# A change to a kernel

A Trainium2 kernel in raw Bass. Each change is traced through the code before it is run; then its result is given, and at the end why.

## The inputs

The reference program's inputs, by name, type and shape:

~~~text
L0_attn_a_X: float32 [8, 256, 128]
L0_attn_a_Wq: float32 [128, 256]
L0_attn_a_Wk: float32 [128, 256]
L0_attn_a_Wv: float32 [128, 256]
L0_attn_a_Wo: float32 [256, 128]
L0_attn_a_lambda_q1: float32 [16, 8]
L0_attn_a_lambda_k1: float32 [16, 8]
L0_attn_a_lambda_q2: float32 [16, 8]
L0_attn_a_lambda_k2: float32 [16, 8]
L0_attn_a_rms_scale: float32 [16]
L0_attn_b_Wq: float32 [128, 128]
L0_attn_b_Wk: float32 [128, 128]
L0_attn_b_Wv: float32 [128, 128]
L0_attn_b_Wo: float32 [128, 128]
L0_ffn_fc1_A: float32 [32, 128, 64]
L0_ffn_fc1_B: float32 [32, 64, 512]
L0_ffn_fc2_A: float32 [32, 512, 64]
L0_ffn_fc2_B: float32 [32, 64, 128]
L0_ffn_fc1_logits: float32 [32]
L0_ffn_fc2_logits: float32 [32]
~~~

## The kernel

This version passes the check below. Parts that the changes do not touch are left out, as marked.

~~~python
from contextlib import ExitStack
import numpy as np
import concourse.bass as bass
from concourse import mybir
F32 = mybir.dt.float32
BF16 = mybir.dt.bfloat16
I32 = mybir.dt.int32
ALU = mybir.AluOpType
ACT = mybir.ActivationFunctionType
AX = mybir.AxisListType.X
P = 128
SEQS, SEQ, D = 8, 256, 128
# ... lines 13 to 15 left out
HEADS, DH = 16, 8
DV = 2 * DH
# ... lines 18 to 27 left out
SCALE = float(1.0 / np.sqrt(DH))
# ... lines 29 to 36 left out
SROWS = TERMS * DH
# ... lines 38 to 54 left out
def hybrid_kernel(nc, X, Wq, Wk, Wv, Wo, lq1, lk1, lq2, lk2, rms_scale, bWq, bWk, bWv, bWo,
# ... lines 56 to 59 left out
    with ExitStack() as ctx:
        def sb(name, shape, dt=F32):
            return ctx.enter_context(nc.sbuf_tensor(name, shape, dt))
        def sem(name):
            return ctx.enter_context(nc.semaphore(name))
# ... lines 65 to 80 left out
        wqkv = sb("wqkv", [P, 3, 2 * D])
        wqk = sb("wqk", [P, 2, 2, P])
        wo_raw = sb("wo_raw", [P, 2, D])
        wo = sb("wo", [P, 2, D])
        rms_col = sb("rms_col", [P, 1])
        wb_raw = sb("wb_raw", [P, 4, D])
        wbT = sb("wbT", [P, 4, D])
        lam_in = sb("lam_in", [P, 4, HEADS * DH])
        lam_prod = sb("lam_prod", [P, 2, HEADS * DH])
        lam_sum = sb("lam_sum", [P, 2, HEADS])
        lam_exp = sb("lam_exp", [P, 2, HEADS])
        lam = sb("lam", [P, HEADS])
        logits = sb("logits", [P, 2, PRIMS])
        lg_negmax = sb("lg_negmax", [P, 2])
        lg_exp = sb("lg_exp", [P, 2, PRIMS])
        lg_sum = sb("lg_sum", [P, 2])
        lg_inv = sb("lg_inv", [P, 2])
        mix = sb("mix", [P, 2, PRIMS])
        mix_col = sb("mix_col", [P, 2, KR])
        w1 = sb("w1", [P, F])
        w2 = sb("w2", [P, FCH, D])
        values = sb("values", [P, TILES, HEADS, DV + 1])
        xn1 = sb("xn1", [P, 2, TPS, D])
        xnT1 = sb("xnT1", [P, 2, SEQ])
        qk_parts = sb("qk_parts_sb", [P, 2, 2, COMPS, SEQ], BF16)
        qk_rest = sb("qk_rest", [P, 2, 2, 512])
        a1T = sb("a1T", [P, KR, P])
        a2T = sb("a2T", [P, 4, F])
        stacks = sb("stacks", [P, 4, 2, HMAPS, SEQ], BF16)
        arena = sb("arena", [P, 20992])
        def carve(at, shape, dt=F32, parts=P):
            n = int(np.prod(shape))
            words = n if dt == F32 else n // 2
            ap = arena[0:parts, at:at + words]
            if dt != F32:
                ap = ap.bitcast(dt)
            names = "abcdef"[:len(shape)]
            if len(shape) > 1:
                ap = ap.rearrange(f"p ({' '.join(names)}) -> p {' '.join(names)}",
                                  **{k: s for k, s in zip(names[1:], shape[1:])})
            return ap, at + words
        a1, at = carve(0, (PRIMS * R,))
        b1, at = carve(at, (KR, F))
        a2, at = carve(at, (FCH, PRIMS, R))
        b2, at = carve(at, (KR, D))
        vaug, at = carve(0, (2, TPS, HEADS, DV + 1))
        rowmax, at = carve(at, (2, TPS, GMAPS))
        shift, at = carve(at, (2, SHIFT_ROWS, SEQ), BF16, GMAPS)
        probs, at = carve(at, (PROBS, BANKS_U, 512))
        ot_sb, at = carve(at, (2, SEQ))
        o_sb, at = carve(at, (2, TPS, MAPS, DV + 1))
        rden, at = carve(at, (TPS, MAPS))
        rden2, at = carve(at, (TPS, HEADS))
        o1, at = carve(at, (TPS, HEADS, DV))
        o2, at = carve(at, (TPS, HEADS, DV))
        o_n, at = carve(at, (TPS, HEADS, DV))
        msum, at = carve(at, (TPS * HEADS,))
        mrms, at = carve(at, (TPS * HEADS,))
        oT, at = carve(at, (TPS, 2, P))
        def part_of(u, side, part):
            return qk_parts[:, u, :, (Q_COMP, K_COMP)[side][part], :]
        def halves(ap):
            return ap.rearrange("p (h t) -> p h t", h=2)
        def stack_rows(slot, side, half, n):
            return stacks[TILE_ROWS * half:TILE_ROWS * half + n, slot, side]
        junk_columns = iter(range(16))
        def load_log_exp(act):
            nc.scalar.preload_act_table_set("natural_log_exp_and_others")
        def load_table(act, function):
            column = next(junk_columns)
            nc.scalar.activation(junk[:, column:column + 1], eps[:], function)
        def fill_ones(slot, filled):
            pair = float(np.array([0x3F803F80], np.uint32).view(np.float32)[0])
            k = stacks[:, slot, 1].rearrange("p m t -> p (m t)").bitcast(F32)
            nc.gpsimd.memset(k, pair).then_inc(filled, 1)
# ... lines 156 to 162 stand in the diff
        fc2_a_in = [sem(f"fc2_a_in{i}") for i in range(4)]
        consts = sem("consts")
        stacks_filled = sem("stacks_filled")
        eps_done = sem("eps_done")
        log_done = sem("log_done")
        stats_done = sem("stats_done")
        moments_done = sem("moments_done")
        rstd_done = sem("rstd_done")
        xn_done = sem("xn_done")
        xT_done = sem("xT_done")
        xnT_done = sem("xnT_done")
        proj_done = sem("proj_done")
        wqk_done = sem("wqk_done")
        high_done = sem("high_done")
        rest_done = sem("rest_done")
        mid_done = sem("mid_done")
        low_done = sem("low_done")
        v_done = sem("v_done")
        parts_out = [sem(f"parts_out{i}") for i in range(2)]
        stack_in = [sem(f"stack_in{i}") for i in range(4)]
        s_lg = sem("s_lg")
        s_lge = sem("s_lge")
        s_mix = sem("s_mix")
        lam_mul = sem("lam_mul")
        s_lam = sem("s_lam")
        s_lame = sem("s_lame")
        wbT_ps = sem("wbT_ps")
        wbT_done = sem("wbT_done")
        wo_done = sem("wo_done")
        fT_ps = sem("fT_ps")
        fT_done = sem("fT_done")
        fT_done_act = sem("fT_done_act")
        acc_done = sem("acc_done")
        w12_done = sem("w12_done")
        def load_stack(eng, g, slot):
            half = slot % 2
            seq = g // 2
            row = GMAPS * SEQ
            whole = parts_dram[seq, half]
            for w, (q_at, k_at) in enumerate(WINDOWS):
                for h in range(2):
                    src = bass.AP(whole.tensor, whole.offset + q_at * P * SEQ + h * HMAPS * SEQ,
                                  [[row, 2 * DH], [(k_at - q_at) * P * SEQ, 2], [1, HMAPS * SEQ]])
                    first = TILE_ROWS * h + 2 * DH * w
                    eng.dma_start(stacks[first:first + 2 * DH, slot].rearrange("p s m t -> p s (m t)"), src)\
                       .then_inc(stack_in[slot], 16)
        def carry_wait(eng, tick):
            eng.sem_inc(tick, 1)
        def token_moments(dve, tick, tile, n, stats_sem, aggr_sem, k, first=0, at=0):
            if past(k):
                dve.wait_ge(aggr_sem, first + 2 * k)
            carry_wait(dve, tick)
            for t in range(n):
                last = nc.vector.bn_stats(stats[:, at + t, :], xs[:, tile + t, :])
            last.then_inc(stats_sem, 1)
            dve.wait_ge(stats_sem, k + 1)
            carry_wait(dve, tick)
            for t in range(n):
                last = nc.vector.bn_aggr(moments_new[:, at + t, :], stats[:, at + t, :])
            last.then_inc(aggr_sem, 1)
            dve.wait_ge(aggr_sem, first + 2 * k + 1)
            nc.vector.tensor_scalar(moments[:, bass.ds(tile, n), :], moments_new[:, at:at + n, :], 1.0, None,
                                    op0=ALU.mult).then_inc(aggr_sem, 1)
        FGROUPS = 4 + KR
        X_BANK, PROJ_BANKS, ACC_BANK, FT_BANK = 0, (1, 2, 3, 7), 4, 5
        FACTORS = (((0, 1), ()), ((2,), (0,)), ((3,), (1,)), ((), (2,)), ((4, 5), (3,)), ((6, 7, 8), (4, 5, 6)),
                   ((9, 10, 11), (7, 8, 9)), ((12, 13), (10, 11)),
                   ((14, 15), (12, 13)), ((16,), (14,)), ((17,), (15,)), ((18,), (16,)), ((19,), (17,)), ((), (18, 19)))
        HEAD_SLOTS = len(FACTORS) - SEQS
        def proj_bank(b, i):
            return ps[:, PROJ_BANKS[(3 * b + i) % 4], :]
# ... lines 234 to 250 left out
                if i < 4:
                    dve.wait_ge(fT_ps, i + 1)
                    nc.vector.tensor_tensor(
                        a1T[:, 4 * i:4 * i + 4, :],
                        ps[:, FT_BANK + i % 2, :].rearrange("p (c d) -> p c d", c=4),
                        mix_col[:, 0, 4 * i:4 * i + 4].unsqueeze(2).to_broadcast([P, 4, P]),
                        op=ALU.mult).then_inc(fT_done, 1)
                elif not scaled_by_scalar(i):
                    dve.wait_ge(fT_ps, i + 1)
                    if i >= 8:
                        dve.wait_ge(acc_done, i - 3)
                    nc.vector.tensor_scalar(a2T[:, (i - 4) % 4, :], ps[:, FT_BANK + i % 2, :],
                                            mix_col[:, 1, i - 4:i - 3], None,
                                            op0=ALU.mult).then_inc(fT_done, 1)
        def factors_tensor(pe, slot):
            def factor_transposes(i):
                if i == 0:
                    pe.wait_ge(fc1_a_in, 16)
                if i >= 4 and i % 4 == 0:
                    pe.wait_ge(fc2_a_in[i // 4 - 1], 16 * FCH)
                if i >= 2:
                    scaled_wait(pe, i - 2)
                for j in range(4):
                    if i < 4:
                        c = 4 * i + j
                        src = a1[:, c * P:(c + 1) * P]
                    else:
                        src = a2[:, j, 2 * (i - 4):2 * (i - 3)].rearrange("p k r -> p (k r)")
                    last = nc.tensor.transpose(ps[:, FT_BANK + i % 2, j * P:(j + 1) * P], src, ident[:])
                last.then_inc(fT_ps, 1)
            def factor_products(i):
                if i < 4:
                    pe.wait_ge(fc1_b_in[i], 16)
                if i == 4:
                    pe.wait_ge(fc2_b_in, 16)
                    pe.wait_ge(w12_done, 1)
                scaled_wait(pe, i)
                for j in range(4):
                    if i < 4:
                        c = 4 * i + j
                        last = nc.tensor.matmul(ps[:, ACC_BANK, :], a1T[:, c, :], b1[:, c, :],
                                                start=(c == 0), stop=(c == KR - 1))
                    else:
                        c = i - 4
                        last = nc.tensor.matmul(ps[:, ACC_BANK, j * P:(j + 1) * P], a2T[:, c % 4, j * P:(j + 1) * P],
                                                b2[:, c, :], start=(c == 0 and j == 0),
                                                stop=(c == KR - 1), skip_group_check=True)
                last.then_inc(acc_done, 1)
            ahead, behind = FACTORS[slot]
            for n in range(max(len(ahead), len(behind))):
                if n < len(behind):
                    factor_products(behind[n])
                if n < len(ahead):
                    factor_transposes(ahead[n])
        def project_sync(sp):
            sp.dma_start(xs[:, 0:4, :], x_tiles[:, 0:4, :]).then_inc(x_in[0], 16)
            for i, w in enumerate((Wq, Wk, Wv)):
                sp.dma_start(wqkv[:, i, :], w).then_inc(w_in, 16)
            for i in range(1, 4):
                sp.dma_start(xs[:, 4 * i:4 * i + 4, :], x_tiles[:, 4 * i:4 * i + 4, :]).then_inc(x_in[i], 16)
            sp.dma_start(a1, fc1_A.rearrange("k d r -> d k r")).then_inc(fc1_a_in, 16)
            for i, w in enumerate((fc1_logits, fc2_logits)):
                sp.dma_start(logits[:, i, :], w.partition_broadcast(P)).then_inc(logits_in, 16)
            def load_fc1_b(quarter):
                c = KR // 4 * quarter
                sp.dma_start(b1[:, c:c + KR // 4], fc1_B.rearrange("k r f -> (k r) f")
                             .rearrange("(c p) f -> p c f", p=P)[:, c:c + KR // 4])\
                  .then_inc(fc1_b_in[quarter], 16)
            def load_fc2_a(quarter):
                c = slice(PRIMS // 4 * quarter, PRIMS // 4 * (quarter + 1))
                for j in range(FCH):
                    sp.dma_start(a2[:, j, c], fc2_A[c, j * P:(j + 1) * P].rearrange("k p r -> p k r"))\
# ... lines 323 to 337 stand in the diff
                    sp.dma_start(parts_dram[b, half, 0:COMPS].rearrange("c p t -> p c t"),
# ... lines 339 to 359 stand in the diff
            pool.wait_ge(consts, 1)
            nc.gpsimd.affine_select(out=ident[:], in_=ident[:], compare_op=ALU.not_equal, fill=1.0,
                                    base=0, pattern=[[-1, P]], channel_multiplier=1).then_inc(consts, 1)
            nc.gpsimd.memset(upto[:], 1.0)
            nc.gpsimd.memset(ones[:], 1.0)
            nc.gpsimd.memset(future[:], 0.0)
            nc.gpsimd.memset(future_bf[:], 0.0).then_inc(consts, 1)
            pool.wait_ge(consts, 3)
            nc.gpsimd.affine_select(out=upto[:], in_=upto[:], compare_op=ALU.is_ge, fill=0.0,
                                    base=0, pattern=[[1, P]], channel_multiplier=-1).then_inc(consts, 1)
            nc.gpsimd.affine_select(out=future_bf[:], in_=future_bf[:], compare_op=ALU.is_ge, fill=NEG,
                                    base=0, pattern=[[0, 2], [-1, P]], channel_multiplier=1)
            nc.gpsimd.affine_select(out=future[:], in_=future[:], compare_op=ALU.is_ge, fill=NEG,
                                    base=0, pattern=[[-1, P]], channel_multiplier=1).then_inc(consts, 1)
            nc.gpsimd.tensor_copy(ident_bf[:], ident[:]).then_inc(consts, 1)
            nc.gpsimd.memset(values[:, :, :, DV], 1.0)
            for slot in range(4):
                fill_ones(slot, stacks_filled)
            for b in range(SEQS):
                for side in range(2):
                    pool.wait_ge(mid_done, 2 * b + side + 1)
                    nc.gpsimd.tensor_tensor(part_of(b % 2, side, 2), halves(qk_rest[:, b % 2, side, :]),
                                            part_of(b % 2, side, 1), op=ALU.subtract).then_inc(low_done, 1)
# ... lines 383 to 400 stand in the diff
            columns(0)
# ... lines 402 to 407 stand in the diff
                    act.wait_ge(proj_done, 3 * b + side + 1)
                    nc.scalar.copy(part_of(b % 2, side, 0), halves(proj_bank(b, side))).then_inc(high_done, 1)
                act.wait_ge(proj_done, 3 * b + 3)
                for t in range(TPS):
                    last = nc.scalar.copy(values[:, TPS * b + t, :, 0:DV],
                                          proj_bank(b, 2)[:, t * 256:(t + 1) * 256]
                                          .rearrange("p (h d) -> p h d", h=HEADS))
                last.then_inc(v_done, 1)
                if b == 0:
                    for i in range(2):
                        act.wait_ge(s_lg, 2)
                        nc.scalar.activation(lg_exp[:, i, :], logits[:, i, :], ACT.Exp,
                                             bias=lg_negmax[:, i:i + 1],
                                             accum_out=lg_sum[:, i:i + 1]).then_inc(s_lge, 1)
                if b == 2:
                    act.wait_ge(s_lam, 2)
                    nc.scalar.activation(lam_exp[:], lam_sum[:], ACT.Exp).then_inc(s_lame, 1)
                if b == 4:
                    act.wait_ge(s_mix, 5)
                scale_factors_scalar(act, b)
            act.wait_ge(wbT_ps, 1)
            nc.scalar.copy(wbT[:].rearrange("p a b -> p (a b)"), ps[:, X_BANK, :]).then_inc(wbT_done, 1)
        def project_vector(dve):
            def first_moments(i):
                dve.wait_ge(x_in[i], 16)
                for t in range(4 * i, 4 * i + 4):
                    nc.vector.bn_stats(stats[:, t, :], xs[:, t, :]).then_inc(stats_done, 1)
                dve.wait_ge(stats_done, 4 * i + 4)
                for t in range(4 * i, 4 * i + 4):
                    nc.vector.bn_aggr(moments[:, t, :], stats[:, t, :]).then_inc(moments_done, 1)
            def rows(b):
                dve.wait_ge(rstd_done, b // 2 + 1)
                if b >= 2:
                    dve.wait_ge(xT_done, b - 1)
                for t in range(TPS):
                    tile = TPS * b + t
                    last = nc.vector.tensor_scalar(xn1[:, b % 2, t, :], xs[:, tile, :],
                                                   moments[:, tile, 0:1], rstd[:, tile:tile + 1],
                                                   op0=ALU.subtract, op1=ALU.mult)
                last.then_inc(xn_done, 1)
            def split(b):
                for side in range(2):
                    dve.wait_ge(high_done, 2 * b + side + 1)
                    if b >= 2:
                        dve.wait_ge(low_done, 2 * (b - 1))
                    nc.vector.tensor_tensor(
                        halves(qk_rest[:, b % 2, side, :]), halves(proj_bank(b, side)),
                        part_of(b % 2, side, 0), op=ALU.subtract).then_inc(rest_done, 1)
                for side in range(2):
                    dve.wait_ge(rest_done, 2 * b + side + 1)
                    nc.vector.tensor_copy(part_of(b % 2, side, 1), halves(qk_rest[:, b % 2, side, :]))\
# ... lines 459 to 468 stand in the diff
                                        negate=True).then_inc(s_lg, 1)
            def mixing_weights():
                dve.wait_ge(s_lge, 2)
                nc.vector.reciprocal(lg_inv[:], lg_sum[:]).then_inc(s_mix, 1)
                dve.wait_ge(s_mix, 1)
                for i in range(2):
                    nc.vector.tensor_scalar(mix[:, i, :], lg_exp[:, i, :], lg_inv[:, i:i + 1], None,
                                            op0=ALU.mult).then_inc(s_mix, 1)
                dve.wait_ge(s_mix, 3)
                for k in range(2):
                    half = slice(64 * k, 64 * k + 64)
# ... lines 480 to 486 stand in the diff
                for i in range(2):
                    dve.wait_ge(lam_mul, i + 1)
                    nc.vector.tensor_reduce(out=lam_sum[:, i, :],
                                            in_=lam_prod[:, i, :].rearrange("p (h d) -> p h d", d=DH),
                                            axis=AX, op=ALU.add).then_inc(s_lam, 1)
            def output_weights():
                dve.wait_ge(s_lame, 1)
                nc.vector.scalar_tensor_tensor(out=lam[:], in0=lam_exp[:, 0, :], scalar=LAMBDA_INIT,
# ... lines 495 to 504 stand in the diff
                    mixing_weights()
                    dve.wait_ge(s_mix, 5)
                if b == 1:
                    lambdas()
                if b == 3:
                    output_weights()
                scale_factors_vector(dve, b)
                if b == 4:
                    dve.wait_ge(acc_done, 4)
                    nc.vector.tensor_copy(w1[:], ps[:, ACC_BANK, :]).then_inc(w12_done, 1)
        def project_tensor(pe):
            pe.wait_ge(consts, 2)
            pe.wait_ge(wqk_done, 2)
            def transposes(b):
                pe.wait_ge(xn_done, b + 1)
                for t in range(TPS):
                    last = nc.tensor.transpose(ps[:, X_BANK, t * P:(t + 1) * P], xn1[:, b % 2, t, :], ident[:])
                last.then_inc(xT_done, 1)
            def bank_free(b, i):
                n = 3 * b + i - 4
                if n >= 0:
                    if n % 3 == 2:
                        pe.wait_ge(v_done, n // 3 + 1)
                    else:
                        pe.wait_ge(rest_done, 2 * (n // 3) + n % 3 + 1)
            transposes(0)
            for b in range(SEQS):
                pe.wait_ge(xnT_done, b + 1)
                if b + 1 < SEQS:
                    transposes(b + 1)
                for side in range(2):
                    bank_free(b, side)
                    for c in range(2):
                        last = nc.tensor.matmul(proj_bank(b, side)[:, c * SEQ:(c + 1) * SEQ],
                                                wqk[:, side, c, :], xnT1[:, b % 2, :],
                                                start=True, stop=True)
                    last.then_inc(proj_done, 1)
                bank_free(b, 2)
                for t in range(TPS):
                    last = nc.tensor.matmul(proj_bank(b, 2)[:, t * 256:(t + 1) * 256],
                                            xnT1[:, b % 2, t * P:(t + 1) * P], wqkv[:, 2, :],
# ... lines 546 to 552 stand in the diff
            pe.wait_ge(wbT_done, 1)
            pe.wait_ge(rest_done, 2 * SEQS)
            pe.wait_ge(v_done, SEQS)
        vaug_done = sem("vaug_done")
        cleared = sem("cleared")
        shift_in = [[sem(f"shift_in{i}{h}") for h in range(2)] for i in range(4)]
        scored = sem("scored")
        maxed = sem("maxed")
        maxT_done = sem("maxT_done")
        shift_hi = sem("shift_hi")
        shift_lo = sem("shift_lo")
        scoredT = sem("scoredT")
        exp_done = sem("exp_done")
        masked = sem("masked")
        pv_done = sem("pv_done")
        ot_copied = sem("ot_copied")
        ott_done = sem("ott_done")
        o_copied = sem("o_copied")
        rden_done = sem("rden_done")
        post = sem("post")
        sq_done = sem("sq_done")
        ms_raw = sem("ms_raw")
        ms_log = sem("ms_log")
        normed = sem("normed")
        nT_done = sem("nT_done")
        oT_done = sem("oT_done")
        oproj_done = sem("oproj_done")
        resid_done = sem("resid_done")
        st2_done = sem("st2_done")
        mom2_done = sem("mom2_done")
        root = sem("root")
        S_BANK, T_BANK, O_BANK, M_BANK = 0, 3, 5, 7
        TAIL = UPS + 1
        TAIL_OUT = L_OPT - UPS
        def turns(eng, emit, amid, head):
            for it in range(UNITS // SLOTS):
                for j in range(SLOTS):
                    emit(it, j)
                    if it == 0 and j <= HEAD_SLOTS:
                        head(j)
            for j in range(L_STAT - UPS + 1):
                amid(j)
                emit(UNITS // SLOTS, j)
        def unit(it, j, lag):
            return SLOTS * it + j - lag
        def group(it, j, lag):
            return (SLOTS // UPG) * it + (j - lag) // UPG
        def seq(it, j, lag):
            return (SLOTS // UPS) * it + (j - lag) // UPS
# ... lines 602 to 607 stand in the diff
                for h in range(2):
                    for part in range(SHIFT_ROWS):
                        row = TILE_ROWS * h + SROWS + part
# ... lines 611 to 618 stand in the diff
                    store_shift(g + 1, (k + 1) % 4)
                    sp.wait_ge(scoredT, BANKS_U * UPG * (g + 1))
                    load_stack(sp, g + 4, k)
            for g in range(GROUPS - 4, GROUPS - 1):
                store_shift(g + 1, (g + 1) % 4)
        def attend_gpsimd(pool, amid):
            def normalise(it, j):
                b = seq(it, j, L_NORM)
                if (j - L_NORM) % UPS == 0 and live(b, SEQS):
                    pool.wait_ge(root, FIRST + b + 1)
                    nc.gpsimd.tensor_tensor(
                        o_n.rearrange("p t h d -> p (t h) d"), o1.rearrange("p t h d -> p (t h) d"),
                        mrms.unsqueeze(2).to_broadcast([P, TPS * HEADS, DV]),
                        op=ALU.mult).then_inc(normed, 1)
            for started in (post, normed):
                pool.sem_inc(started, FIRST)
            def emit(it, j):
                n = unit(it, j, L_EXP)
                if live(n, UNITS):
                    r = (j - L_EXP) % PROBS
                    for s in range(BANKS_U):
                        pool.wait_ge(exp_done, BANKS_U * n + s + 1)
                        carry_wait(pool, tick_pool)
                        if s < 2:
                            diag = probs[:, r, s, :].rearrange("p (m q) -> p m q", m=2)[:, :, 0:P]
                        else:
                            diag = probs[:, r, s, :].rearrange("p (m q) -> p m q", m=UMAPS)
                        nc.gpsimd.affine_select(out=diag, in_=diag, compare_op=ALU.is_ge, fill=0.0, base=0,
                                                pattern=[[0, 2 if s < 2 else UMAPS], [1, P]],
                                                channel_multiplier=-1).then_inc(masked, 1)
                        if s == 1:
                            normalise(it, j)
                else:
                    normalise(it, j)
                b = seq(it, j, L_DEN)
                if (j - L_DEN) % UPS == 0 and live(b, SEQS):
                    v = (j - L_DEN) // UPS % 2
                    num = o_sb[:, v].rearrange("p t (h c) d -> p (t h) c d", c=2)
                    inv = rden.rearrange("p t (h c) -> p (t h) c", c=2)
                    pool.wait_ge(rden_done, b + 1)
                    if past(b):
                        pool.wait_ge(post, FIRST + 4 * b)
                        pool.wait_ge(normed, FIRST + b)
                    nc.gpsimd.tensor_tensor(rden2, rden.rearrange("p t (h c) -> p t h c", c=2)[:, :, :, 1],
                                            lam[:].unsqueeze(1).to_broadcast([P, TPS, HEADS]),
                                            op=ALU.mult).then_inc(post, 1)
                    nc.gpsimd.tensor_tensor(o1.rearrange("p t h d -> p (t h) d"), num[:, :, 0, 0:DV],
                                            inv[:, :, 0:1].to_broadcast([P, TPS * HEADS, DV]),
                                            op=ALU.mult).then_inc(post, 1)
                b = seq(it, j, L_DIFF)
                if (j - L_DIFF) % UPS == 0 and live(b, SEQS):
                    v = (j - L_DIFF) // UPS % 2
                    num = o_sb[:, v].rearrange("p t (h c) d -> p (t h) c d", c=2)
                    pool.wait_ge(post, FIRST + 4 * b + 1)
                    nc.gpsimd.tensor_tensor(
                        o2.rearrange("p t h d -> p (t h) d"), num[:, :, 1, 0:DV],
                        rden2.rearrange("p t h -> p (t h)").unsqueeze(2).to_broadcast([P, TPS * HEADS, DV]),
                        op=ALU.mult).then_inc(post, 1)
                    pool.wait_ge(post, FIRST + 4 * b + 3)
                    nc.gpsimd.tensor_tensor(o1, o1, o2, op=ALU.subtract).then_inc(post, 1)
            turns(pool, emit, amid, lambda slot: None)
        def attend_scalar(act, amid):
            def emit(it, j):
                n = unit(it, j, L_EXP)
                g = group(it, j, L_SHIFT)
                if live(n, UNITS):
                    r = (j - L_EXP) % PROBS
                    if past(n - PROBS + 1):
                        act.wait_ge(pv_done, n - PROBS + 1)
                    for s in range(BANKS_U):
                        act.wait_ge(scoredT, BANKS_U * n + s + 1)
                        bank = T_BANK + (j - L_EXP + s) % 2
# ... lines 691 to 703 left out
                if live(n, UNITS):
# ... lines 705 to 708 left out
                    nc.scalar.copy(ot_sb[:, r, :], ps[:, O_BANK + r, 0:SEQ]).then_inc(ot_copied, 1)
                n = unit(it, j, L_OT)
                if live(n, UNITS):
# ... lines 712 to 717 left out
                    nc.scalar.copy(o_sb[:, v, :, UMAPS * u:UMAPS * u + UMAPS, :],
                                   src[:, :, :, 0:DV + 1]).then_inc(o_copied, 1)
                columns(it, j)
                b = seq(it, j, L_VAUG)
                if (j - L_VAUG) % UPS == 0 and live(b, SEQS):
                    if past(b - 1):
                        act.wait_ge(pv_done, UPS * (b - 1))
                    nc.scalar.copy(vaug[:, (j - L_VAUG) // UPS % 2].rearrange("p t h d -> p t (h d)"),
# ... lines 726 to 745 left out
            def columns(it, j):
                b = seq(it, j, L_OPT)
                if (j - L_OPT) % UPS == 0 and live(b, SEQS):
                    act.wait_ge(nT_done, FIRST + b + 1)
                    nc.scalar.copy(oT.rearrange("p a b c -> p (a b c)"), ps[:, M_BANK, :])\
# ... lines 751 to 759 left out
            def head(slot):
                if slot < HEAD_SLOTS:
                    scale_factors_scalar(act, SEQS + slot)
                if slot == HEAD_SLOTS - 1:
                    act.wait_ge(acc_done, FGROUPS)
                    nc.scalar.copy(w2[:].rearrange("p a b -> p (a b)"), ps[:, ACC_BANK, :]).then_inc(w12_done, 1)
            turns(act, emit, amid, head)
        def attend_vector(dve, amid):
# ... lines 768 to 792 left out
            def emit(it, j):
# ... lines 794 to 818 left out
                if (j - L_DEN) % UPS == 0 and live(b, SEQS):
# ... lines 820 to 823 left out
                    nc.vector.reciprocal(rden, o_sb[:, v, :, :, DV]).then_inc(rden_done, 1)
# ... lines 825 to 835 left out
        def attend_tensor(pe, amid):
# ... lines 837 to 845 left out
            def scores(it, j, s, m):
# ... lines 847 to 849 left out
                q, k = (stack_rows(j // UPG % 4, side, half, SROWS) for side in range(2))
# ... lines 851 to 877 left out
            def shifted(it, j, s, m):
# ... lines 879 to 882 left out
                q, k = (stack_rows(jj // UPG % 4, side, half, XROWS) for side in range(2))
# ... lines 884 to 908 left out
            def weigh_values(it, j, t):
# ... lines 910 to 920 left out
                for m in range(UMAPS):
                    head = 2 * (jj % UPS) + m // 2
                    if t == 0:
                        nc.tensor.matmul(ps[32 * m:32 * m + DV + 1, O_BANK + r, 0:SEQ], vaug[:, v, 0, head, :],
                                         probs[:, p, m // 2, m % 2 * SEQ:m % 2 * SEQ + SEQ],
                                         start=True, stop=False, skip_group_check=True)
                    else:
                        last = nc.tensor.matmul(ps[32 * m:32 * m + DV + 1, O_BANK + r, P:SEQ],
# ... lines 929 to 1036 left out
        def feed_columns_scalar(act, S, k):
# ... lines 1038 to 1040 left out
            nc.scalar.copy(f_xnT[:, k % 2, :], ps[:, k % 2, :]).then_inc(S["xnT"], 1)
# ... lines 1042 to 1079 left out
        def feed_store_sync(sp):
            for k in range(TILES // BT):
                sp.wait_ge(F2["res"], k + 1)
                sp.dma_start(out_tiles[:, BT * k:BT * k + BT, :], xs[:, BT * k:BT * k + BT, :])\
                  .then_inc(F2["stored"], 16)
            sp.wait_ge(F2["stored"], 16 * TILES // BT)
        E1 = DH + 1
        EG = 3
# ... lines 1088 to 1113 left out
        def linear_gpsimd(pool, amid):
            pool.sem_inc(L["oraw"], FIRST)
            def emit(it, u):
                b, w = 2 * it + u - BACK, (u - BACK) % 2
                if live(b, SEQS):
# ... lines 1119 to 1121 left out
                    for t in range(TPS):
                        last = nc.gpsimd.tensor_tensor(
                            o[:, w, t, :].rearrange("p (h e) -> p e h", e=DH), nd[:, w, t, 0:DH, :],
                            inv[:, w, t, :].unsqueeze(1).to_broadcast([P, DH, HEADS]), op=ALU.mult)
# ... lines 1126 to 1131 left out
                if live(b, SEQS):
                    for t in range(TPS):
# ... lines 1134 to 1137 left out
                        kh = phi[:, w, t, D:2 * D].rearrange("p (h d) -> p h d", d=DH)
                        vh = vb[:, w, t, :].rearrange("p (h e) -> p e h", e=DH)
                        nc.gpsimd.tensor_tensor(
                            kv[:, w, t, 0:DH, :].rearrange("p e (h d) -> p e h d", d=DH),
                            kh.unsqueeze(1).to_broadcast([P, DH, HEADS, DH]),
                            vh.unsqueeze(3).to_broadcast([P, DH, HEADS, DH]), op=ALU.mult)\
                            .then_inc(L["kv"], 1)
                        nc.gpsimd.tensor_copy(kv[:, w, t, DH, :], phi[:, w, t, D:2 * D])\
                            .then_inc(L["kv"], 1)
            slots(pool, emit, amid)
        def linear_scalar(act, amid):
            def emit(it, u):
# ... lines 1150 to 1158 left out
                if live(b, SEQS):
                    for t in range(TPS):
# ... lines 1161 to 1167 left out
                        nc.scalar.copy(vb[:, w, t, :], ps[:, 1 + t, 2 * D:3 * D]).then_inc(L["v"], 1)
# ... lines 1169 to 1172 left out
                if live(b, SEQS):
# ... lines 1174 to 1176 left out
                    nc.scalar.copy(xnT[:, u, :], ps[:, 0, 0:TPS * P]).then_inc(L["xnT"], 1)
                b, w = 2 * it + u - BACK, (u - BACK) % 2
                if live(b, SEQS):
# ... lines 1180 to 1182 left out
                    nc.scalar.copy(oT_l[:, w, :], ps[:, 7, 0:TPS * P]).then_inc(L["oTs"], 1)
            slots(act, emit, amid)
        def linear_vector(dve, amid):
# ... lines 1186 to 1197 left out
            def sum_width(it, u, t):
                b, w = 2 * it + u - SUM, (u - SUM) % 2
                if live(b, SEQS):
# ... lines 1201 to 1203 left out
                    nc.vector.tensor_reduce(
                        out=nd[:, w, t].rearrange("p e h -> p (e h)"),
                        in_=prod[:, t].rearrange("p e (h d) -> p (e h) d", d=DH), axis=AX,
# ... lines 1207 to 1217 left out
            def emit(it, u):
# ... lines 1219 to 1228 left out
                if live(b, SEQS):
                    dve.wait_ge(L["nd"], TPS * (b + 1))
                    nc.vector.reciprocal(inv[:, w], nd[:, w, :, DH, :]).then_inc(L["inv"], 1)
# ... lines 1232 to 1240 left out
        def linear_tensor(pe, amid):
            pe.sem_inc(L["out"], FIRST)
            pe.sem_inc(L["oT"], FIRST)
            def running_sums(it, u, i):
                b, w = 2 * it + u - SUM, (u - SUM) % 2
                if live(b, SEQS):
# ... lines 1247 to 1251 left out
                    rows = kv[:, w, t, EG * e:EG * e + EG, :].rearrange("p e d -> p (e d)")
                    last = nc.tensor.matmul(bank, upto[:], rows, start=True, stop=(t == 0))
                    if t == 1:
                        rows = kv[:, w, 0, EG * e:EG * e + EG, :].rearrange("p e d -> p (e d)")
                        last = nc.tensor.matmul(bank, ones[:], rows, start=False, stop=True)
# ... lines 1257 to 1297 left out
        with nc.Block() as block:
            @block.sync
            def _(sp):
                project_sync(sp)
                attend_sync(sp)
                feed_store_sync(sp)
# ... lines 1304 to 1475 left out
def kernel(**inputs):
# ... lines 1477 to 1486 left out
    for i, (shape, dtype) in enumerate(_OUTS):
# ... lines 1488 to 1492 left out
~~~

## The check

Each version is built for the chip and then run in the instruction-level simulator with its race detector on. The run must end, and the outputs must be finite and agree with the reference within bounds. A version can fail by a data race, a semaphore race, a deadlock, NaN or inf, wrong values, a read of memory that it has not written, or a refusal by the build. The simulator fills memory that was never written with NaN and refuses most reads of bytes that still belong to an earlier tile. The race detector takes semaphore waits and drains, with what follows from them, as order. Queue order serves between TensorE's matmuls and transposes, except in the row-tile case below; on another engine it does not order a compute instruction's write after an earlier compute instruction's read, whatever the distance. It also counts as data races, when nothing orders them, two engines on one PSUM bank and 32-partition quadrant, reads included; two matmuls from different row tiles of one tiling mode into one bank and quadrant; and two Pool instructions in which different Q7 cores both read or both write the same 16 partitions, the cores being counted from each operand's start partition. A wait on an engine's compute instruction covers its earlier compute instructions. Most reads of SBUF or PSUM bytes last written under another tensor's name are refused, padding included.

## Change 1, to the kernel above

~~~diff
--- before.py
+++ after.py
@@ -156,7 +156,8 @@
         x_in = [sem(f"x_in{i}") for i in range(4)]
         w_in = sem("w_in")
         tick_pool, tick_dve = sem("tick_pool"), sem("tick_dve")
-        small_in, logits_in = sem("small_in"), sem("logits_in")
+        lam_loaded, wb_in, logits_in = sem("lam_loaded"), sem("wb_in"), sem("logits_in")
+        wo_in = sem("wo_in")
         rms_in = sem("rms_in")
         fc1_a_in, fc2_b_in = sem("fc1_a_in"), sem("fc2_b_in")
         fc1_b_in = [sem(f"fc1_b_in{i}") for i in range(4)]
@@ -323,15 +324,7 @@
                       .then_inc(fc2_a_in[quarter], 16)
             load_fc1_b(0)
             load_fc1_b(1)
-            for i, w in enumerate((bWq, bWk, bWv, bWo)):
-                sp.dma_start(wb_raw[:, i, :], w).then_inc(small_in, 16)
-            sp.dma_start(wo_raw[:, :, :], Wo.rearrange("(c p) n -> p c n", p=P)).then_inc(small_in, 16)
-            for i, w in enumerate((lq1, lk1, lq2, lk2)):
-                sp.dma_start(lam_in[:, i, :],
-                             w.rearrange("h d -> (h d)").partition_broadcast(P)).then_inc(small_in, 16)
-            for i in range(P // DV):
-                sp.dma_start(rms_col[DV * i:DV * (i + 1), :],
-                             rms_scale.rearrange("(p a) -> p a", a=1)).then_inc(rms_in, 16)
+            load_fc1_b(2)
             for b in range(SEQS):
                 sp.wait_ge(low_done, 2 * b + 2)
                 for half in range(2):
@@ -339,21 +332,29 @@
                                  qk_parts[:, b % 2, half]).then_inc(parts_out[b % 2], 16)
                 sp.dma_start(parts_dram[b, :, K0_AGAIN].rearrange("h p t -> p h t"),
                              part_of(b % 2, 1, 0)).then_inc(parts_out[b % 2], 16)
-                if b < 2:
-                    load_fc1_b(2 + b)
-                if b == 2:
+                if b == 0:
+                    load_fc1_b(3)
+                    for i, w in enumerate((lq1, lk1, lq2, lk2)):
+                        sp.dma_start(lam_in[:, i, :],
+                                     w.rearrange("h d -> (h d)").partition_broadcast(P)).then_inc(lam_loaded, 16)
+                if b == 1:
                     sp.dma_start(b2, fc2_B.rearrange("k r f -> (k r) f").rearrange("(c p) f -> p c f", p=P))\
                       .then_inc(fc2_b_in, 16)
-                if b == 6:
+                if b == 5:
                     sp.wait_ge(parts_out[0], 48)
                     sp.wait_ge(stacks_filled, 4)
                     load_stack(sp, 0, 0)
-                if 3 <= b < 7:
-                    load_fc2_a(b - 3)
-                if b == 6:
+                if 2 <= b < 6:
+                    load_fc2_a(b - 2)
+                if b == 2:
+                    sp.dma_start(wo_raw[:, :, :], Wo.rearrange("(c p) n -> p c n", p=P)).then_inc(wo_in, 16)
+                    for i in range(P // DV):
+                        sp.dma_start(rms_col[DV * i:DV * (i + 1), :],
+                                     rms_scale.rearrange("(p a) -> p a", a=1)).then_inc(rms_in, 16)
+                if b == 5:
                     load_stack(sp, 1, 1)
-            for u in range(2):
-                sp.wait_ge(parts_out[u], 48 * SEQS // 2)
+                    for i, w in enumerate((bWq, bWk, bWv, bWo)):
+                        sp.dma_start(wb_raw[:, i, :], w).then_inc(wb_in, 16)
         def project_gpsimd(pool):
             nc.gpsimd.memset(eps[:], LN_EPS).then_inc(eps_done, 1)
             nc.gpsimd.memset(ident[:], 0.0).then_inc(consts, 1)
@@ -383,18 +384,18 @@
         def project_scalar(act):
             act.wait_ge(eps_done, 1)
             load_log_exp(act)
-            for i in range(4):
-                if i == 1:
-                    act.wait_ge(w_in, 16 * 3)
-                    for side in range(2):
-                        nc.scalar.copy(wqk[:, side].rearrange("k c (d m) -> k c d m", d=DH),
-                                       wqkv[:, side].rearrange("k (c m d) -> k c d m", c=2, d=DH))\
-                            .then_inc(wqk_done, 1)
+            def first_roots(i):
                 c = slice(4 * i, 4 * i + 4)
                 act.wait_ge(moments_done, 4 * i + 4)
                 nc.scalar.activation(log_var[:, c], moments[:, c, 1], ACT.Ln, bias=eps[:, 0:1]).then_inc(log_done, 1)
                 act.wait_ge(log_done, i + 1)
                 nc.scalar.activation(rstd[:, c], log_var[:, c], ACT.Exp, scale=-0.5).then_inc(rstd_done, 1)
+            first_roots(0)
+            act.wait_ge(w_in, 16 * 3)
+            for side in range(2):
+                nc.scalar.copy(wqk[:, side].rearrange("k c (d m) -> k c d m", d=DH),
+                               wqkv[:, side].rearrange("k (c m d) -> k c d m", c=2, d=DH))\
+                    .then_inc(wqk_done, 1)
             def columns(b):
                 act.wait_ge(xT_done, b + 1)
                 nc.scalar.copy(xnT1[:, b % 2, :], ps[:, X_BANK, 0:SEQ]).then_inc(xnT_done, 1)
@@ -402,6 +403,8 @@
             for b in range(SEQS):
                 if b + 1 < SEQS:
                     columns(b + 1)
+                if b < 3:
+                    first_roots(b + 1)
                 if b >= 2:
                     act.wait_ge(parts_out[b % 2], 48 * (b // 2))
                 for side in range(2):
@@ -459,10 +462,8 @@
                         .then_inc(mid_done, 1)
             first_moments(0)
             rows(0)
+            rows(1)
             first_moments(1)
-            rows(1)
-            first_moments(2)
-            first_moments(3)
             dve.wait_ge(logits_in, 16 * 2)
             for i in range(2):
                 nc.vector.tensor_reduce(out=lg_negmax[:, i:i + 1], in_=logits[:, i, :], axis=AX, op=ALU.max,
@@ -480,7 +481,7 @@
                     nc.vector.tensor_copy(mix_col[half], mix[half].rearrange("p i (c k) -> p i c k", k=2)[:, :, :, k])\
                         .then_inc(s_mix, 1)
             def lambdas():
-                dve.wait_ge(small_in, 16 * 9)
+                dve.wait_ge(lam_loaded, 16 * 4)
                 for i in range(2):
                     nc.vector.tensor_tensor(lam_prod[:, i, :], lam_in[:, 2 * i, :], lam_in[:, 2 * i + 1, :],
                                             op=ALU.mult).then_inc(lam_mul, 1)
@@ -495,10 +496,13 @@
                                                in1=lam_exp[:, 1, :], op0=ALU.add, op1=ALU.subtract)\
                     .then_inc(s_lam, 1)
                 dve.wait_ge(rms_in, 16 * P // DV)
+                dve.wait_ge(wo_in, 16)
                 nc.vector.tensor_scalar(wo[:], wo_raw[:], rms_col[:, 0:1], 1.0 - LAMBDA_INIT,
                                         op0=ALU.mult, op1=ALU.mult).then_inc(wo_done, 1)
             for b in range(SEQS):
                 split(b)
+                if b < 2:
+                    first_moments(b + 2)
                 if b + 2 < SEQS:
                     rows(b + 2)
                 if b == 0:
@@ -546,7 +550,7 @@
                                             start=True, stop=True)
                 last.then_inc(proj_done, 1)
                 factors_tensor(pe, b)
-            pe.wait_ge(small_in, 16 * 9)
+            pe.wait_ge(wb_in, 16 * 4)
             for i in range(4):
                 last = nc.tensor.transpose(ps[:, X_BANK, i * P:(i + 1) * P], wb_raw[:, i, :], ident[:])
             last.then_inc(wbT_ps, 1)
@@ -602,6 +606,7 @@
         def shifts_before(it, j):
             return (SLOTS // UPG) * it + (j - L_SHIFT - 1) // UPG + 1
         def attend_sync(sp):
+            sp.wait_ge(parts_out[1], 48)
             load_stack(sp, 2, 2)
             def store_shift(g, slot):
                 sp.wait_ge(shift_lo, g + 1)
@@ -611,8 +616,10 @@
                         sp.dma_start(stacks[row:row + 1, slot, 0],
                                      shift[HMAPS * h:HMAPS * (h + 1), slot % 2, part, :])\
                           .then_inc(shift_in[slot][h], 16)
+            load_stack(sp, 3, 3)
             store_shift(0, 0)
-            load_stack(sp, 3, 3)
+            for u in range(2):
+                sp.wait_ge(parts_out[u], 48 * SEQS // 2)
             for it in range(GROUPS // 4 - 1):
                 for k in range(4):
                     g = 4 * it + k
~~~

### Trace

**Step 1. The hunks in order.**
- Semaphores: `small_in` becomes `lam_loaded` and `wb_in`; `wo_in` is new.
- `project_sync`, preamble: the `wb_raw`, `wo_raw`, `lam_in` and `rms_col` loads leave; `load_fc1_b(2)` enters.
- `project_sync`, loop: `load_fc1_b(3)` and `lam_in` at b=0; `b2` at b=1; `wo_raw` and `rms_col` at b=2; `load_fc2_a` at b=2..5; stacks 0 and 1, then `wb_raw`, at b=5. The two final `parts_out` waits leave.
- `project_scalar`: `first_roots(0)` comes before the `wqk` copies, and `first_roots(1..3)` move into trips 0..2 after `columns(b + 1)`.
- `project_vector`: `rows(1)` comes before `first_moments(1)`; `first_moments(2)` and `(3)` follow `split(0)` and `split(1)`. Waits become `lam_loaded` 64 and an added `wo_in` 16.
- `project_tensor`: `wb_in` 64 replaces `small_in` 144.
- `attend_sync`: `parts_out[1]` 48 precedes stack 2, stack 3 is loaded before `store_shift(0, 0)`, and the 192 waits follow it.

**Step 2. Do the new semaphore totals match?** `lam_in`: four DMAs give 64, and the wait is `16 * 4`. `wb_raw`: four give 64, and `pe.wait_ge(wb_in, 16 * 4)` asks for that. `wo_raw`: one gives 16. `rms_col`: P // DV = 8 DMAs give 128, and `16 * P // DV` is 128. Each wait needs the full total of its own semaphore, so the Trainium skill's DMA page warning, that an intermediate count says nothing about which bytes landed, does not apply.

**Step 3. Can DVE and ACT block each other at the start?** DVE: `first_moments(0)` takes `moments_done` to 4. ACT `first_roots(0)` waits 4 and sets `rstd_done` 1. `rows(0)` needs 0//2+1 = 1 and `rows(1)` needs 1//2+1 = 1. Both read tiles 0..3, which are group 0. DVE then runs `first_moments(1)`, giving `moments_done` 8, and the logit maxima, whose DMAs SP issues before any wait on compute.
ACT copies `wqk`. PE passes `wqk_done` 2 and does `transposes(0)`. `columns(0)` gives `xnT_done` 1, and PE does `transposes(1)` because `xn_done` is already 2. In trip 0, ACT `columns(1)` passes on `xT_done` 2, `first_roots(1)` passes on `moments_done` 8, and then the projection copies raise `high_done`. `split(0)` gets its values. The start moves.

**Step 4. The middle trips.** DVE b=0: `split(0)`, `first_moments(2)` (12), then `rows(2)`, which needs `rstd_done` 2. That came from `first_roots(1)` ahead of the copies `split(0)` consumed. `mixing_weights` needs `s_lge` 2, raised at the end of ACT trip 0, whose inputs are `s_lg` 2 and `proj_done` 3. No loop back to DVE.
ACT b=1: `columns(2)` needs `xT_done` 3, hence `xn_done` 3 from `rows(2)`, already emitted. `first_roots(2)` needs 12, also emitted. It sets `rstd_done` 3.
DVE b=1: `split(1)`, `first_moments(3)` (16), then `rows(3)` with `rstd_done` 2. `lambdas` waits on DMAs that SP issued at its b=0, after `low_done` 2. That count needs only `split(0)` and Pool.
ACT b=2: `columns(3)` uses `rows(3)`; `first_roots(3)` needs 16 and sets 4; `s_lam` 2 comes from DVE b=1.
DVE b=2 calls `rows(4)` (needs 3), b=3 `rows(5)` (3), b=4 `rows(6)` (4), b=5 `rows(7)` (4). All are met.

**Step 5. Does a same-engine read lose its wait?** `rows(b)` on DVE reads `moments` that DVE wrote. The vector page says consecutive DVE operations do not make a read after write safe. Here `dve.wait_ge(rstd_done, b // 2 + 1)` comes after ACT waited `moments_done, 4 * i + 4` for the same group, so it orders the write. `bn_aggr` has its own `stats_done, 4 * i + 4`; groups still run 0,1,2,3 and use different columns of `stats`. On ACT, `rstd` reads `log_var` after `log_done, i + 1`, and i still ascends.

**Step 6. `output_weights` at DVE b=3.** SP issues `wo_raw` and `rms_col` at b=2 after `low_done` 6. That needs `split(2)`, already behind DVE b=3. `s_lame` comes from ACT b=2. The tensor_scalar reads `wo_raw` after `wo_in` and `rms_col` after `rms_in`. PE no longer learns of the lambda and `wo_raw` loads through `small_in`; its shown code there reads only `wb_raw`, `ident` and projection data, so nothing printed lost its guard.

**Step 7. Factor loads.** Products 0..3 wait for `fc1_b_in[0..3]`; quarter 3 is issued at SP b=0 and used in PE slot 4. `transposes` i=4 is in slot 4 and waits `fc2_a_in[0]`, issued at SP b=2. i=8 is in slot 5 with quarter 1 at b=3; i=12 in slot 7 with quarter 2 at b=4; i=16 in head slot 9 with quarter 3 at b=5. `b2` is needed at product 4 in slot 5, and is issued at b=1. `a1`, `b1`, `a2`, `b2` are consecutive carves, so loading earlier overwrites none of the others. Attention carves over them are written later, as before.

**Step 8. Stacks 0 and 1 at b=5.** `parts_out[0]` takes 48 from each of b=0, 2, 4. Could b=2's increments fill the 48 before b=0 landed? b=2's stores are issued after `low_done` 6, which rests on ACT's copy behind `act.wait_ge(parts_out[b % 2], 48 * (b // 2))`, 48 at b=2. So all of b=0 landed before any b=2 increment. Groups 0 and 1 have seq 0, so they read only `parts_dram[0]`. `stacks_filled` 4 still precedes the first stack write, and Pool's fills precede its split loop.

**Step 9. Stacks 2 and 3 without the 192 waits.** seq = 2//2 = 3//2 = 1, so only the b=1 stores matter. These raise `parts_out[1]` to 48. b=3's stores come only after ACT's trip 3 waited 48, by the same chain, so the wait at 48 is not ambiguous. Slots 2 and 3 are first written here; Pool's fills are covered by the earlier `stacks_filled` wait. The next stack is g + 4 = 4, seq 2. It follows both `sp.wait_ge(parts_out[u], 48 * SEQS // 2)` at 192, which covers four trips of 48 per parity.

**Step 10. Does moving `store_shift(0, 0)` behind stack 3 block anything?** It waits `shift_lo` 1, produced from group 0's scores, which use slot 0. Stack 3 waits for no compute, so it cannot hold this up. The writes go to slots 3 and 0, which are disjoint. The 192 waits rest only on DMAs already issued, and ACT's largest wait in projection is 48 * 3 = 144. PE at its end needs `wb_in`, issued at SP b=5 after `low_done` 12, with no dependence on attention.

**Step 11. `qk_parts` reuse and left-out lines.** ACT's and DVE's writes of `part_of(b % 2, ...)` in trips 2..7 still follow ACT's `parts_out` wait; nothing printed rewrites `qk_parts` after trip 7. Later phases' use of it is left out and not judged. Two extra semaphores are a small growth; the total cannot be formed.

**Step 12. Weighing.** No cycle, unguarded read or ambiguous count turned up. The riskiest new access is stacks 2 and 3 reading `parts_dram[1]` with later stores outstanding; `sp.wait_ge(parts_out[1], 48)` together with ACT's wait at trip 3 closes it. The next riskiest is `first_roots` inside the loop, closed by `first_moments(b + 2)` standing before `rows(b + 2)`. The forecast is a pass.

Verdict before the run: it passes the check (chance of passing: 91 in 100).

### Result

The version passed the check. It also gave the right result on a Trainium2 chip.

## Why change 1 passed

A near version deadlocked:

~~~text
DeadlockException: Deadlock detected!
simulate(): machine quiescent with 52 timeline(s) still parked — deadlock:
  core 0 I-1245: parked on SemWait { wait: SyncWait { sync_type: semaphore, id: 147, ant_name: Some("s_lam"), wait_mode: sem_ge_imm, wait_value: Some(2), wait_reg: None }, receive_overhead_ns: 8 }
  core 0 I-2695: parked on SemWait { wait: SyncWait { sync_type: semaphore, id: 107, ant_name: Some("small_in"), wait_mode: sem_ge_imm, wait_value: Some(144), wait_reg: None }, receive_overhead_ns: 7 }
[cut]
~~~

From that version to this one:

~~~diff
--- before.py
+++ after.py
@@ -157,5 +157,6 @@
         w_in = sem("w_in")
         tick_pool, tick_dve = sem("tick_pool"), sem("tick_dve")
-        small_in, logits_in = sem("small_in"), sem("logits_in")
+        lam_loaded, wb_in, logits_in = sem("lam_loaded"), sem("wb_in"), sem("logits_in")
+        wo_in = sem("wo_in")
         rms_in = sem("rms_in")
         fc1_a_in, fc2_b_in = sem("fc1_a_in"), sem("fc2_b_in")
@@ -336,5 +337,5 @@
                     for i, w in enumerate((lq1, lk1, lq2, lk2)):
                         sp.dma_start(lam_in[:, i, :],
-                                     w.rearrange("h d -> (h d)").partition_broadcast(P)).then_inc(small_in, 16)
+                                     w.rearrange("h d -> (h d)").partition_broadcast(P)).then_inc(lam_loaded, 16)
                 if b == 1:
                     sp.dma_start(b2, fc2_B.rearrange("k r f -> (k r) f").rearrange("(c p) f -> p c f", p=P))\
@@ -347,4 +348,5 @@
                     load_fc2_a(b - 2)
                 if b == 2:
+                    sp.dma_start(wo_raw[:, :, :], Wo.rearrange("(c p) n -> p c n", p=P)).then_inc(wo_in, 16)
                     for i in range(P // DV):
                         sp.dma_start(rms_col[DV * i:DV * (i + 1), :],
@@ -353,6 +355,5 @@
                     load_stack(sp, 1, 1)
                     for i, w in enumerate((bWq, bWk, bWv, bWo)):
-                        sp.dma_start(wb_raw[:, i, :], w).then_inc(small_in, 16)
-                    sp.dma_start(wo_raw[:, :, :], Wo.rearrange("(c p) n -> p c n", p=P)).then_inc(small_in, 16)
+                        sp.dma_start(wb_raw[:, i, :], w).then_inc(wb_in, 16)
         def project_gpsimd(pool):
             nc.gpsimd.memset(eps[:], LN_EPS).then_inc(eps_done, 1)
@@ -481,5 +482,5 @@
                         .then_inc(s_mix, 1)
             def lambdas():
-                dve.wait_ge(small_in, 16 * 9)
+                dve.wait_ge(lam_loaded, 16 * 4)
                 for i in range(2):
                     nc.vector.tensor_tensor(lam_prod[:, i, :], lam_in[:, 2 * i, :], lam_in[:, 2 * i + 1, :],
@@ -496,4 +497,5 @@
                     .then_inc(s_lam, 1)
                 dve.wait_ge(rms_in, 16 * P // DV)
+                dve.wait_ge(wo_in, 16)
                 nc.vector.tensor_scalar(wo[:], wo_raw[:], rms_col[:, 0:1], 1.0 - LAMBDA_INIT,
                                         op0=ALU.mult, op1=ALU.mult).then_inc(wo_done, 1)
@@ -549,5 +551,5 @@
                 last.then_inc(proj_done, 1)
                 factors_tensor(pe, b)
-            pe.wait_ge(small_in, 16 * 9)
+            pe.wait_ge(wb_in, 16 * 4)
             for i in range(4):
                 last = nc.tensor.transpose(ps[:, X_BANK, i * P:(i + 1) * P], wb_raw[:, i, :], ident[:])
~~~

The easiest place to break is `lambdas()`, which DVE runs in trip 1, before `split(2)`. It now waits `dve.wait_ge(lam_loaded, 16 * 4)`. All four increments come from DMAs that SP issues at `b == 0` behind `low_done` 2, which needs only `split(0)` and Pool.

The near version waited `small_in` 144 there. Only 64 could arrive early. The `wb_raw` and `wo_raw` loads, 80 more, stood at `b == 5` behind `low_done` 12. That needs `split(2)` to `split(5)`, all behind the waiting DVE, so SP stops at `low_done` 6 in trip 2.

In the message, I-1245, parked on `s_lam` 2, is likely ACT in trip 2. I-2695, on `small_in` 144, is by the code the DVE wait: PE's own stands after its projection loop, and `bank_free(3, 1)` there waits `rest_done` 5, which needs `split(2)`. The message names no engine.

`wo_raw` also had to leave `b == 5`: `output_weights()` in DVE trip 3 would block SP's trip 5 in the same way (not run). It is now issued at `b == 2` with `wo_in` 16. PE waits `wb_in` 64 only after its projection loop. The rule, that a wait must not need a DMA queued behind that wait's own results, comes from the code.

The trace in hindsight. Step 4 decided it: the lambda DMAs go out at SP's b=0 after `low_done` 2. Steps 2, 6 and 10 cover the totals, `wo_in` and `wb_in`.

Step 9, "Slots 2 and 3 are first written here": `fill_ones` had already written side 1 of all four slots; `stacks_filled` 4 orders that.

Step 12, "closed by `first_moments(b + 2)` standing before `rows(b + 2)`": `rows(2)` and `rows(3)` need `rstd_done` 2, from `moments_done` 8. Among the `rows` calls, group 2 is first needed by `rows(4)`, group 3 by `rows(6)`; ACT's `first_roots(2)` and `first_roots(3)` need them earlier, in trips 1 and 2, ahead of the copies that `split(1)` and `split(2)` wait for. Step 12 also left the `small_in` split out of its ranking.

Step 11's doubts on left-out lines are settled for this run by the pass.

To carry over. When loads that share one semaphore are moved to different trips of an issuing loop, check for each waiter that every increment its total needs is issued before the issuing queue depends on work behind that waiter.
